# A change to a kernel

A Trainium2 kernel in raw Bass. Each change is traced through the code before it is run; then its result is given, and at the end why.

## The inputs

From the reference program:

~~~python
kernel_name = 'mk_cond_resid_d2_seqx_r2_b13ec0'
~~~

The reference program's inputs, by name, type and shape:

~~~text
x: float32 [8, 1024, 512]
cond_512: float32 [8, 256]
L0_cond_weight: float32 [512, 512]
L0_cond_bias: float32 [512]
L0_cond_affine_w: float32 [512, 256]
L0_cond_affine_b: float32 [512]
L1_cond_k_aff_w: float32 [512, 256]
L1_cond_k_aff_b: float32 [512]
L1_cond_k_w: float32 [512, 512]
L1_cond_k_b: float32 [512]
L1_cond_o_aff_w: float32 [512, 256]
L1_cond_o_aff_b: float32 [512]
L1_cond_o_w: float32 [512, 512]
L1_cond_o_b: float32 [512]
~~~

## The kernel

This version passes the check below. Lines that stand in the diff are not repeated here, as marked.

~~~python
from contextlib import ExitStack
import concourse.bass as bass
from concourse import mybir
F32 = mybir.dt.float32
F32R = mybir.dt.float32r
ALU = mybir.AluOpType
ACT = mybir.ActivationFunctionType
AX_X = mybir.AxisListType.X
P = 128
HEADS = 16
EPS = 1e-8
CLAMP = 256.0
DMA = 16
def build(nc, xT, condT, wT, affT, aff_b, lin_b, block_ones, token_mask, head_diag, dim_eye, outT):
    F, NT = xT.shape
    SD, B = condT.shape
    HD = F // HEADS
    KB = F // P
    SB = SD // P
    HR = P // HD
    T = 256
    N = NT // T
    PER_BATCH = NT // B // T
    TB = T // HR
    TG = P // HEADS
    NG = T // TG
    GJ = NG // HR
    NC = HEADS + HD
    SU = NG // GJ
# ... lines 30 to 35 stand in the diff
    L0, K, O = range(3)
    assert HR == 4 and TG == 8 and GJ * NC <= 512 and NG * HEADS == 512 and W == 2 * GJ
    xT_v = xT.rearrange("(k p) t -> p k t", p=P)
    outT_v = outT.rearrange("(k p) t -> p k t", p=P)
    with ExitStack() as ctx:
        def sb(name, shape, dt=F32):
            return ctx.enter_context(nc.sbuf_tensor(name, [P] + shape, dt))
        def ps(name, shape):
            return ctx.enter_context(nc.psum_tensor(name, [P] + shape, F32))
        def sem(name):
            return ctx.enter_context(nc.semaphore(name))
        w_hi = [sb(f"w_hi{l}", [KB, F], F32R) for l in range(3)]
        w_lo = [sb(f"w_lo{l}", [KB, F], F32R) for l in range(3)]
        style = [sb(f"style{l}", [KB, B]) for l in range(3)]
        style_sq = [sb(f"style_sq{l}", [KB, B]) for l in range(3)]
        demod = [sb(f"demod{l}", [KB, B]) for l in range(3)]
        norm = [sb(f"norm{l}", [KB, B]) for l in range(3)]
        affb_sb = [sb(f"affb{l}", [KB]) for l in range(3)]
        bias_sb = [sb(f"bias{l}", [KB]) for l in range(3)]
        cond_sb = sb("cond", [SB, B])
        ones_f = sb("ones_f", [P])
        ones_r = sb("ones_r", [P], F32R)
        tok_mask = sb("tok_mask", [TG])
# ... lines 59 to 68 stand in the diff
        mx = sb("mx", [NG])
        mx_hi, mx_lo = sb("mx_hi", [NG], F32R), sb("mx_lo", [NG], F32R)
        md_hi, md_lo = sb("md_hi", [NG, HEADS], F32R), sb("md_lo", [NG, HEADS], F32R)
        ex = sb("ex", [NG, HEADS])
        ex_hi, ex_lo = sb("ex_hi", [NG, HEADS], F32R), sb("ex_lo", [NG, HEADS], F32R)
        rcp = sb("rcp", [NG, HEADS])
        err = sb("err", [NG, HEADS])
        prob = sb("prob", [NG, HEADS])
# ... lines 77 to 103 stand in the diff
        a_xhi, v_xlo = sem("a_xhi"), sem("v_xlo")
        v_clip, v_x1 = sem("v_clip"), sem("v_x1")
        a_x1hi, v_x1lo = sem("a_x1hi"), sem("v_x1lo")
        a_krhs = sem("a_krhs")
        pe_s, a_sv = sem("pe_s"), sem("a_sv")
        v_max, v_mhi, v_mlo, v_diag = sem("v_max"), sem("v_mhi"), sem("v_mlo"), sem("v_diag")
        pe_c, v_sub, a_exp = sem("pe_c"), sem("v_sub"), sem("a_exp")
        v_ehi, v_elo, pe_d = sem("v_ehi"), sem("v_elo"), sem("pe_d")
        a_ln, a_rcp, v_err, v_rcp = sem("a_ln"), sem("a_rcp"), sem("v_err"), sem("v_rcp")
        v_prob, v_pbd = sem("v_prob"), sem("v_pbd")
        pe_pv, a_y, v_yr = sem("pe_pv"), sem("a_y"), sem("v_yr")
        a_yhi, v_ylo = sem("a_yhi"), sem("v_ylo")
        v_out = sem("v_out")
        def pe_steps(i):
            def blocks(l, c):
                return [("lin", l, c, m) for m in range(KB)] if 0 <= c < N else []
# ... lines 120 to 129 stand in the diff
                    block_no[step[1:]] = len(block_no)
        def done(l, c, m):
            return block_no[(l, c, m)] + 1
        block = ctx.enter_context(nc.Block())
        @block.sync
        def _(sp):
            def load_x(c):
# ... lines 137 to 154 stand in the diff
                c = i - 1
                if 0 <= c < N:
                    if c == 0:
                        sp.wait_ge(g_zero, 1)
# ... lines 159 to 168 stand in the diff
            for b in range(2):
# ... lines 170 to 215 stand in the diff
                pe.wait_ge(ld_kbd, DMA * HR * (c + 1))
                if c == 0:
                    pe.wait_ge(v_eye, 1)
                for j in range(SU):
                    if SU * c + j >= 2:
                        pe.wait_ge(a_sv, SU * c + j - 1)
                    for q in range(GJ):
                        for u in range(2):
                            g = j * W + 2 * q + u
                            mm = pe.matmul(s_ps[64 * u:64 * u + 64, j % 2, q * NC:(q + 1) * NC],
                                           k_bd[:, :, g], k_rhs[:, :, g], start=True, stop=True)
                    mm.then_inc(pe_s, 1)
            def over_token(c, ready, hi, lo, raised):
                pe.wait_ge(ready, c + 1)
                for r in (hi, lo):
                    mm = pe.matmul(cd_ps[:, :], ones_r[:, :], r[:, :, :].rearrange("p g h -> p (g h)"),
                                   start=(r is hi), stop=(r is lo))
                mm.then_inc(raised, 1)
            def pv(c):
                pe.wait_ge(v_pbd, c + 1)
                if c == 0:
                    pe.wait_ge(v_norm, 3)
                for q in range(GJ):
                    if q % PB == 0 and c:
                        pe.wait_ge(a_y, NPB * (c - 1) + q // PB + 1)
                    for j in range(HR):
                        grp = j * GJ + q
                        mm = pe.matmul(y_ps[HD * j:HD * (j + 1), q // PB, (q % PB) * P:(q % PB + 1) * P],
                                       sv_sb[:, c % 2, grp, HEADS:NC],
# ... lines 245 to 257 stand in the diff
                    elif step[0] == "scores":
                        scores(step[1])
                    elif step[0] == "max":
                        if step[1] == 0:
                            pe.wait_ge(a_ones, 1)
                        else:
                            pe.wait_ge(v_err, step[1])
                        over_token(step[1], v_diag, md_hi, md_lo, pe_c)
                    else:
                        over_token(step[1], v_elo, ex_hi, ex_lo, pe_d)
        @block.scalar
        def _(act):
            def evacuate(l, c, m, out):
                act.wait_ge(pe_lin, done(l, c, m))
                b = c // PER_BATCH
                src = lin_ps[:, block_no[(l, c, m)] % NLB, 0:T]
                if l == O:
# ... lines 275 to 317 stand in the diff
                act.wait_ge(a_ln, c + 1)
                act.activation(rcp[:], rcp[:], ACT.Exp, scale=-1.0).then_inc(a_rcp, 1)
            def x1_hi_of(c, h):
# ... lines 321 to 335 stand in the diff
                               ACT.Copy).then_inc(a_sv, 1)
            def evacuate_y(c, k):
                if c and k == 0:
                    act.wait_ge(v_yr, c)
                act.wait_ge(pe_pv, NPB * c + k + 1)
                act.activation(y_sb[:, :, :, k * 2 * PB:(k + 1) * 2 * PB].rearrange("p h b w -> p w b h"),
                               y_ps[:, k, :].rearrange("p (w b h) -> p w b h", b=HR, h=HEADS),
                               ACT.Copy).then_inc(a_y, 1)
            def exponentials(c):
# ... lines 345 to 416 stand in the diff
            def demod_of(l):
                dve.wait_ge(pe_norm, l + 1)
                dve.tensor_scalar(norm[l][:], y_ps[:, 1, l * KB * B:(l + 1) * KB * B]
# ... lines 420 to 440 stand in the diff
                        v = dve.tensor_copy(yr_sb[HD * hr:HD * (hr + 1), :, j * TB:(j + 1) * TB],
                                            y_v[HD * j:HD * (j + 1), hr::HR, :])
# ... lines 443 to 449 stand in the diff
                dve.tensor_tensor(x1h, x1h, x_sb[:, c % 2, h * half:(h + 1) * half], ALU.add).then_inc(v_x1, 1)
            def maxima(c):
                dve.wait_ge(a_sv, SU * (c + 1))
                dve.tensor_reduce(out=mx[:], in_=sv_sb[:, c % 2, :, 0:HEADS], axis=AX_X,
                                  op=ALU.max).then_inc(v_max, 1)
                dve.wait_ge(v_max, c + 1)
                dve.tensor_copy(mx_hi[:], mx[:]).then_inc(v_mhi, 1)
                dve.wait_ge(v_mhi, c + 1)
                dve.tensor_tensor(mx_lo[:], mx[:], mx_hi[:], ALU.subtract).then_inc(v_mlo, 1)
                dve.wait_ge(v_mlo, c + 1)
                for src, dst in ((mx_hi, md_hi), (mx_lo, md_lo)):
                    v = dve.tensor_tensor(dst[:], src[:].unsqueeze(2).to_broadcast([P, NG, HEADS]),
                                          diag[:].unsqueeze(1).to_broadcast([P, NG, HEADS]), ALU.mult)
                v.then_inc(v_diag, 1)
# ... lines 464 to 470 stand in the diff
                dve.tensor_tensor(err[:], rcp[:], cd_ps[:, :].rearrange("p (g h) -> p g h", h=HEADS),
                                  ALU.mult).then_inc(v_err, 1)
                dve.wait_ge(v_err, c + 1)
                dve.scalar_tensor_tensor(out=rcp[:], in0=err[:], scalar=2.0, in1=rcp[:],
                                         op0=ALU.subtract, op1=ALU.mult).then_inc(v_rcp, 1)
                dve.wait_ge(v_rcp, c + 1)
                dve.scalar_tensor_tensor(out=prob[:], in0=rcp[:], scalar=-1.0, in1=ex[:],
                                         op0=ALU.mult, op1=ALU.mult).then_inc(v_prob, 1)
            def spread_probabilities(c):
                dve.wait_ge(v_prob, c + 1)
                dve.wait_ge(pe_pv, NPB * c)
                for t in range(TG):
                    v = dve.tensor_scalar(p_bd[:, :, t, :], prob[:], tok_mask[:, t:t + 1], None, ALU.mult)
                v.then_inc(v_pbd, 1)
            def subtract_maxima(c):
                dve.wait_ge(pe_c, c + 1)
                dve.tensor_tensor(ex[:], sv_sb[:, c % 2, :, 0:HEADS],
                                  cd_ps[:, :].rearrange("p (g h) -> p g h", h=HEADS),
                                  ALU.subtract).then_inc(v_sub, 1)
            def split_exponentials(c):
                dve.wait_ge(a_exp, c + 1)
# ... lines 492 to 537 stand in the diff
def kernel(**inputs):
    import numpy as np
    import concourse.bacc as bacc
    from concourse.bass_utils import run_bass_kernel_spmd
    x = np.asarray(inputs["x"])
    B, L, F = x.shape
    part = np.arange(P)
    cols = lambda v: np.ascontiguousarray(np.asarray(v).reshape(F // P, P).T)
    turned = lambda a: np.ascontiguousarray(np.asarray(a).T)
    arrays = {"xT": turned(x.reshape(B * L, F)), "condT": turned(inputs["cond_512"])}
    for l, (w, aw, ab, b) in enumerate(_LAYERS):
        arrays[f"wT{l}"], arrays[f"affT{l}"] = turned(inputs[w]), turned(inputs[aw])
        arrays[f"aff_b{l}"], arrays[f"lin_b{l}"] = cols(inputs[ab]), cols(inputs[b])
    HD = F // HEADS
    arrays["block_ones"] = (part[:, None] // HEADS == part[None, :] // HEADS).astype(np.float32)
    arrays["token_mask"] = (part[:, None] // HEADS == np.arange(P // HEADS)[None, :]).astype(np.float32)
    arrays["head_diag"] = (part[:, None] % HEADS == np.arange(HEADS)[None, :]).astype(np.float32)
    arrays["dim_eye"] = (part[:, None] % HD == np.arange(HD)[None, :]).astype(np.float32)
    nc = bacc.Bacc("TRN2", target_bir_lowering=False, num_devices=1)
    d = {n: nc.dram_tensor(n, a.shape, mybir.dt.from_np(a.dtype), kind="ExternalInput").ap() for n, a in arrays.items()}
    outT = nc.dram_tensor("outT", (F, B * L), F32, kind="ExternalOutput").ap()
    three = lambda n: [d[f"{n}{l}"] for l in range(3)]
    build(nc, d["xT"], d["condT"], three("wT"), three("affT"), three("aff_b"), three("lin_b"),
          d["block_ones"], d["token_mask"], d["head_diag"], d["dim_eye"], outT)
    r = run_bass_kernel_spmd(nc, [arrays], core_ids=[0])
    return np.ascontiguousarray(r.results[0]["outT"].T).reshape(B, L, F)
~~~

## The check

Each version is built for the chip and then run in the instruction-level simulator with its race detector on. The run must end, and the outputs must be finite and agree with the reference within bounds. A version can fail by a data race, a semaphore race, a deadlock, NaN or inf, wrong values, a read of memory that it has not written, or a refusal by the build. The simulator fills memory that was never written with NaN and refuses most reads of bytes that still belong to an earlier tile.

## Change 1, to the kernel above

~~~diff
--- before.py
+++ after.py
@@ -30,6 +30,8 @@
     PB = 512 // P
     NPB = GJ // PB
     W = TB // HR
+    DEPTH = 4
+    NX1 = DEPTH + 1
     NLB = 3
     GAIN = (float(SD) ** -0.5, 1.0, 1.0)
     SCALE = float(HD) ** -0.5
@@ -59,10 +61,10 @@
         diag = sb("diag", [HEADS])
         eye = sb("eye", [HD])
         x_sb = sb("x", [2, KB, T])
-        x1_sb = sb("x1", [4, KB, T])
+        x1_sb = sb("x1", [NX1, KB, T])
         x_hi, x_lo = sb("x_hi", [KB, T], F32R), sb("x_lo", [KB, T], F32R)
         x1_hi, x1_lo = sb("x1_hi", [KB, T], F32R), sb("x1_lo", [KB, T], F32R)
-        kx_sb = sb("kx", [KB, T])
+        kx_sb = sb("kx", [2, KB, T])
         k_rhs = sb("k_rhs", [NC, TB])
         k_bd = sb("k_bd", [HR * HEADS, TB])
         sv_sb = sb("sv", [2, NG, NC])
@@ -77,27 +79,28 @@
         p_bd = sb("p_bd", [NG, TG, HEADS])
         y_sb = sb("y", [HEADS, HR, W])
         yr_sb = sb("yr", [KB, T])
-        y_hi, y_lo = sb("y_hi", [KB, T], F32R), sb("y_lo", [KB, T], F32R)
+        y_hi, y_lo = sb("y_hi", [2, KB, T], F32R), sb("y_lo", [2, KB, T], F32R)
         o_sb = sb("o", [2, KB, T])
-        aff_v = [k_rhs[:, :, :].rearrange("p a b -> p (a b)")[:, l * SB * F:(l + 1) * SB * F]
-                 .rearrange("p (s f) -> p s f", s=SB) for l in range(3)]
-        pbd_flat = p_bd[:, :, :, :].rearrange("p a b c -> p (a b c)")
-        w_raw = [pbd_flat[:, 0:KB * F], pbd_flat[:, KB * F:2 * KB * F], sb("w_raw2", [KB * F])[:, :]]
-        w_raw = [w.rearrange("p (k f) -> p k f", k=KB) for w in w_raw]
-        w_sq = sb("w_sq", [KB, F])
+        def halves(t, a, b, n=2):
+            names = [f"d{d}" for d in range(len(t.shape) - 1)]
+            flat = t.rearrange(f"p {' '.join(names)} -> p ({' '.join(names)})")
+            return [flat[:, h * a * b:(h + 1) * a * b].rearrange("p (a b) -> p a b", a=a) for h in range(n)]
+        aff_v = [halves(t, SB, F, 1)[0] for t in (o_sb[:, 0], y_sb[:, :, :, :], yr_sb[:, :, :])]
+        w_raw = halves(p_bd[:, :, :, :], KB, F) + halves(sv_sb[:, :, :, :], KB, F, 1)
+        w_sq = halves(k_bd[:, :, :], KB, F, 1) + halves(x1_sb[:, 1:NX1], KB, F)
         lin_ps = ps("lin_ps", [NLB, 512])
         s_ps = ps("s_ps", [2, 512])
         cd_ps = ps("cd_ps", [512])
         y_ps = ps("y_ps", [NPB, 512])
         ld_const = [sem(f"ld_const{l}") for l in range(3)]
-        ld_small = sem("ld_small")
+        ld_first, ld_small = sem("ld_first"), sem("ld_small")
         ld_x = [sem(f"ld_x{i}") for i in range(2)]
         ld_kbd = sem("ld_kbd")
         st_o = [sem(f"st_o{i}") for i in range(2)]
         g_zero = sem("g_zero")
         v_eye = sem("v_eye")
         pe_style, v_style = sem("pe_style"), sem("v_style")
-        v_ssq, v_wsq = sem("v_ssq"), sem("v_wsq")
+        v_ssq, v_wsq, g_wsq = sem("v_ssq"), sem("v_wsq"), sem("g_wsq")
         pe_norm, v_norm, a_norm, v_demod = sem("pe_norm"), sem("v_norm"), sem("a_norm"), sem("v_demod")
         a_whi, v_wlo, a_ones = sem("a_whi"), sem("v_wlo"), sem("a_ones")
         pe_lin, a_lin = sem("pe_lin"), sem("a_lin")
@@ -120,10 +123,12 @@
             def one(step, c):
                 return [(step, c)] if 0 <= c < N else []
             l0, k, h = blocks(L0, i), blocks(K, i), KB // 2
-            return (l0 + [("setup", K)] * (i == 0) + one("sum", i - 2) + blocks(O, i - 3) + one("scores", i - 1)
-                    + k[:h] + one("pv", i - 2) + k[h:] + one("max", i - 1) + [("setup", O)] * (i == 0))
+            o = blocks(O, i - 4)
+            return (l0[:h] + one("max", i - 2) + l0[h:] + [("setup", K)] * (i == 0) + [("setup", O)] * (i == 1)
+                    + o[:1] + one("sum", i - 2) + o[1:] + k
+                    + one("scores", i - 1) + one("pv", i - 2))
         block_no = {}
-        ITER = N + 3
+        ITER = N + DEPTH
         for i in range(ITER):
             for step in pe_steps(i):
                 if step[0] == "lin":
@@ -137,18 +142,19 @@
                 if c >= 2:
                     sp.wait_ge(v_x1, 2 * (c - 1))
                 sp.dma_start(x_sb[:, c % 2], xT_v[:, :, c * T:(c + 1) * T]).then_inc(ld_x[c % 2], DMA)
-            sp.dma_start(cond_sb[:], condT.rearrange("(s p) b -> p s b", p=P)).then_inc(ld_small, DMA)
-            sp.dma_start(aff_v[0], affT[0].rearrange("(s p) f -> p s f", p=P)).then_inc(ld_small, DMA)
+            def load_affine(l, landed):
+                sp.dma_start(aff_v[l], affT[l].rearrange("(s p) f -> p s f", p=P)).then_inc(landed, DMA)
+                sp.dma_start(affb_sb[l][:], aff_b[l]).then_inc(landed, DMA)
+            sp.dma_start(cond_sb[:], condT.rearrange("(s p) b -> p s b", p=P)).then_inc(ld_first, DMA)
+            load_affine(L0, ld_first)
+            load_x(0)
+            for l in (K, O):
+                sp.dma_start(w_raw[l], wT[l].rearrange("(k p) f -> p k f", p=P)).then_inc(ld_const[l], DMA)
+                load_affine(l, ld_small)
+            for l in range(3):
+                sp.dma_start(bias_sb[l][:], lin_b[l]).then_inc(ld_small, DMA)
             for src, dst in [(block_ones, ones_f), (token_mask, tok_mask), (head_diag, diag), (dim_eye, eye)]:
                 sp.dma_start(dst[:], src).then_inc(ld_small, DMA)
-            for l in range(3):
-                sp.dma_start(affb_sb[l][:], aff_b[l]).then_inc(ld_small, DMA)
-                sp.dma_start(bias_sb[l][:], lin_b[l]).then_inc(ld_small, DMA)
-            for l in (1, 2):
-                sp.dma_start(aff_v[l], affT[l].rearrange("(s p) f -> p s f", p=P)).then_inc(ld_small, DMA)
-            load_x(0)
-            for l in (1, 2):
-                sp.dma_start(w_raw[l], wT[l].rearrange("(k p) f -> p k f", p=P)).then_inc(ld_const[l], DMA)
             for i in range(ITER):
                 if i + 1 < N:
                     load_x(i + 1)
@@ -159,10 +165,10 @@
                     else:
                         sp.wait_ge(pe_s, SU * c)
                     for tb in range(HR):
-                        sp.wait_ge(a_krhs, HR * c + tb + 1)
+                        sp.wait_ge(a_krhs, 2 * (HR * c + tb + 1))
                         sp.dma_start(k_bd[HD * tb:HD * (tb + 1), tb * HEADS:(tb + 1) * HEADS, :],
                                      k_rhs[HD * tb:HD * (tb + 1), 0:HEADS, :]).then_inc(ld_kbd, DMA)
-                c = i - 3
+                c = i - 4
                 if 0 <= c < N:
                     sp.wait_ge(v_out, 2 * (c + 1))
                     sp.dma_start(outT_v[:, :, c * T:(c + 1) * T], o_sb[:, c % 2]).then_inc(st_o[c % 2], DMA)
@@ -170,46 +176,54 @@
                 sp.wait_ge(st_o[b], DMA * len(range(b, N, 2)))
         @block.gpsimd
         def _(pool):
+            for l in (K, O):
+                pool.wait_ge(ld_const[l], DMA)
+                pool.tensor_tensor(w_sq[l], w_raw[l], w_raw[l], ALU.mult).then_inc(g_wsq, 1)
+            pool.wait_ge(pe_norm, 1)
             pool.memset(k_bd[:, :, :], 0.0).then_inc(g_zero, 1)
         @block.tensor
         def _(pe):
-            operands = {L0: (x_hi, x_lo), K: (x1_hi, x1_lo), O: (y_hi, y_lo)}
+            operands = {L0: (x_hi, x_lo), K: (x1_hi, x1_lo)}
             split = {L0: (a_xhi, v_xlo), K: (a_x1hi, v_x1lo), O: (a_yhi, v_ylo)}
             def linear(l, c, m):
                 n = block_no[(l, c, m)]
                 if m == 0:
-                    pe.wait_ge(split[l][0], (c + 1) * (2 if l == K else 1))
-                    pe.wait_ge(split[l][1], (c + 1) * (2 if l == K else 1))
+                    pe.wait_ge(split[l][0], 2 * (c + 1))
+                    pe.wait_ge(split[l][1], 2 * (c + 1))
                     if c == 0:
                         pe.wait_ge(a_whi, l + 1)
                         pe.wait_ge(v_wlo, l + 1)
                 if n >= NLB:
                     pe.wait_ge(a_lin, n - NLB + 1)
-                hi, lo = operands[l]
+                hi, lo = (y_hi[:, c % 2], y_lo[:, c % 2]) if l == O else operands[l]
                 passes = [(k, w, r) for k in range(KB)
                           for w, r in ((w_hi[l], hi), (w_hi[l], lo), (w_lo[l], hi))]
                 for q, (k, w, r) in enumerate(passes):
                     mm = pe.matmul(lin_ps[:, n % NLB, 0:T], w[:, k, m * P:(m + 1) * P], r[:, k, :],
                                    start=(q == 0), stop=(q == len(passes) - 1))
                 mm.then_inc(pe_lin, 1)
-            def styles():
-                pe.wait_ge(ld_small, DMA * SMALL)
-                for l in range(3):
-                    for m in range(KB):
-                        for s in range(SB):
-                            mm = pe.matmul(y_ps[:, 0, (l * KB + m) * B:(l * KB + m + 1) * B],
-                                           aff_v[l][:, s, m * P:(m + 1) * P], cond_sb[:, s, :],
-                                           start=(s == 0), stop=(s == SB - 1))
-                    mm.then_inc(pe_style, 1)
+            def styles(l):
+                pe.wait_ge(ld_first, DMA * FIRST)
+                if l:
+                    pe.wait_ge(ld_small, DMA * SMALL)
+                    pe.wait_ge(v_style, l)
+                for m in range(KB):
+                    for s in range(SB):
+                        mm = pe.matmul(y_ps[:, 0, (l * KB + m) * B:(l * KB + m + 1) * B],
+                                       aff_v[l][:, s, m * P:(m + 1) * P], cond_sb[:, s, :],
+                                       start=(s == 0), stop=(s == SB - 1))
+                mm.then_inc(pe_style, 1)
             def norms(l):
                 pe.wait_ge(v_ssq, l + 1)
-                pe.wait_ge(v_wsq, l + 1)
-                if l:
+                if l == L0:
+                    pe.wait_ge(v_wsq, 1)
+                else:
+                    pe.wait_ge(g_wsq, l)
                     pe.wait_ge(v_norm, l)
                 for m in range(KB):
                     for k in range(KB):
                         mm = pe.matmul(y_ps[:, 1, (l * KB + m) * B:(l * KB + m + 1) * B],
-                                       w_sq[:, k, m * P:(m + 1) * P], style_sq[l][:, k, :],
+                                       w_sq[l][:, k, m * P:(m + 1) * P], style_sq[l][:, k, :],
                                        start=(k == 0), stop=(k == KB - 1))
                 mm.then_inc(pe_norm, 1)
             def scores(c):
@@ -245,13 +259,14 @@
                                        p_bd[:, grp].rearrange("p t h -> p (t h)"), start=True, stop=True)
                     if q % PB == PB - 1:
                         mm.then_inc(pe_pv, 1)
-            styles()
+            styles(L0)
             norms(L0)
             for i in range(ITER):
                 for step in pe_steps(i):
                     if step[0] == "lin":
                         linear(*step[1:])
                     elif step[0] == "setup":
+                        styles(step[1])
                         norms(step[1])
                     elif step[0] == "pv":
                         pv(step[1])
@@ -275,43 +290,49 @@
                     src = src.rearrange("p (j b w) -> p j b w", j=HR, b=HR)
                 act.activation(out, src, ACT.Identity, bias=bias_sb[l][:, m:m + 1],
                                scale=demod[l][:, m, b:b + 1]).then_inc(a_lin, 1)
-            def hi_part(l, c, out, src, k0, k1, raised):
+            def hi_part(l, c, h, out, src, raised):
                 b = c // PER_BATCH
-                for k in range(k0, k1):
+                for k in range(h * KB // 2, (h + 1) * KB // 2):
                     a = act.activation(out[:, k], src[:, k], ACT.Copy, scale=style[l][:, k, b:b + 1])
                 a.then_inc(raised, 1)
-            def x_hi_of(c):
+            def x_hi_of(c, h):
                 act.wait_ge(ld_x[c % 2], DMA * (c // 2 + 1))
                 if c:
                     act.wait_ge(pe_lin, done(L0, c - 1, KB - 1))
-                hi_part(L0, c, x_hi, x_sb[:, c % 2], 0, KB, a_xhi)
+                hi_part(L0, c, h, x_hi, x_sb[:, c % 2], a_xhi)
             def layer_setup(l):
                 act.wait_ge(ld_const[l], DMA)
                 act.activation(w_hi[l][:], w_raw[l], ACT.Copy).then_inc(a_whi, 1)
             def roots(l):
                 act.wait_ge(v_norm, l + 1)
                 act.activation(norm[l][:], norm[l][:], ACT.Sqrt).then_inc(a_norm, 1)
-            def copy_k(c, tb):
-                if tb == 0:
+            def copy_k(c, part):
+                tb, h = part // 2, part % 2
+                if part == 0:
                     act.wait_ge(a_lin, done(K, c, KB - 1))
-                    if c == 0:
-                        act.wait_ge(pe_style, 3)
-                    else:
+                    if c:
                         act.wait_ge(pe_s, SU * c)
-                for hr in range(HR):
+                for hr in range(h * HR // 2, (h + 1) * HR // 2):
                     a = act.activation(k_rhs[HD * tb:HD * (tb + 1), hr:HEADS:HR, :],
-                                       kx_sb[HD * hr:HD * (hr + 1), :, tb * TB:(tb + 1) * TB], ACT.Copy)
+                                       kx_sb[HD * hr:HD * (hr + 1), c % 2, :, tb * TB:(tb + 1) * TB], ACT.Copy)
                 a.then_inc(a_krhs, 1)
             act.dma_start(w_raw[0], wT[0].rearrange("(k p) f -> p k f", p=P)).then_inc(ld_const[0], DMA)
             layer_setup(L0)
             act.wait_ge(v_style, 1)
-            x_hi_of(0)
+            x_hi_of(0, 0)
+            x_hi_of(0, 1)
+            roots(L0)
             layer_setup(K)
-            layer_setup(O)
             act.wait_ge(ld_small, DMA * SMALL)
             act.activation(ones_r[:], ones_f[:], ACT.Copy).then_inc(a_ones, 1)
-            roots(L0)
             act.wait_ge(v_demod, 1)
+            def roots_of_k(_):
+                roots(K)
+                act.wait_ge(v_demod, 2)
+            def roots_of_o(_):
+                layer_setup(O)
+                roots(O)
+                act.wait_ge(v_demod, 3)
             def guess_reciprocal(c):
                 act.wait_ge(pe_d, c + 1)
                 act.activation(rcp[:], cd_ps[:, :].rearrange("p (g h) -> p g h", h=HEADS), ACT.Ln).then_inc(a_ln, 1)
@@ -321,15 +342,18 @@
                 if c and h == 0:
                     act.wait_ge(pe_lin, done(K, c - 1, KB - 1))
                 act.wait_ge(v_x1, 2 * c + h + 1)
-                hi_part(K, c, x1_hi, x1_sb[:, c % 4], h * KB // 2, (h + 1) * KB // 2, a_x1hi)
-            def y_hi_of(c):
+                hi_part(K, c, h, x1_hi, x1_sb[:, c % NX1], a_x1hi)
+            def y_hi_of(c, h):
                 act.wait_ge(v_yr, c + 1)
-                if c:
-                    act.wait_ge(pe_lin, done(O, c - 1, KB - 1))
-                hi_part(O, c, y_hi, yr_sb, 0, KB, a_yhi)
+                if c >= 2:
+                    act.wait_ge(pe_lin, done(O, c - 2, KB - 1))
+                hi_part(O, c, h, y_hi[:, c % 2], yr_sb, a_yhi)
             def evacuate_scores(c, j):
                 if c >= 2 and j == 0:
                     act.wait_ge(pe_pv, NPB * (c - 1))
+                if c == 0 and j == 0:
+                    act.wait_ge(v_wlo, 3)
+                    act.wait_ge(g_wsq, 2)
                 act.wait_ge(pe_s, SU * c + j + 1)
                 act.activation(sv_sb[:, c % 2, j * GJ:(j + 1) * GJ, :],
                                s_ps[:, j % 2, 0:GJ * NC].rearrange("p (g n) -> p g n", n=NC),
@@ -345,72 +369,67 @@
                 act.wait_ge(v_sub, c + 1)
                 act.activation(ex[:], ex[:], ACT.Exp, scale=SCALE).then_inc(a_exp, 1)
             for i in range(ITER):
-                c0, c1, c2, c3 = (i - s if 0 <= i - s < N else None for s in range(4))
-                if c1 is not None:
-                    copy_k(c1, 1)
-                if c0 is not None and c0 >= 4:
-                    act.wait_ge(v_out, 2 * (c0 - 3))
-                for m in range(KB):
-                    if c0 is not None:
-                        evacuate(L0, c0, m, x1_sb[:, c0 % 4, m])
-                    if c3 is not None and m == 0:
-                        y_hi_of(c3)
-                    if c1 is not None and m in (1, 2):
-                        copy_k(c1, m + 1)
-                if c2 is not None:
-                    guess_reciprocal(c2)
+                c0, c1, c2, c3, c4 = range(i, i - 5, -1)
+                if 5 <= i < N:
+                    act.wait_ge(v_out, 2 * (i - 4))
+                if i in (1, 3):
+                    act.wait_ge(pe_norm, 2 if i == 1 else 3)
+                def l0_out(c, m):
+                    evacuate(L0, c, m, x1_sb[:, c % NX1, m])
+                def k_out(c, m):
+                    if m == 0 and c >= 2:
+                        act.wait_ge(a_krhs, 2 * HR * (c - 1))
+                    evacuate(K, c, m, kx_sb[:, c % 2, m])
+                def o_out(c, m):
+                    if m == 0 and c >= 2:
+                        act.wait_ge(st_o[c % 2], DMA * (c // 2))
+                    evacuate(O, c, m, o_sb[:, c % 2, m].rearrange("p (b j w) -> p j b w", b=HR, j=HR))
+                order = [
+                    (c0, l0_out, 0), (c1, copy_k, 2), (c0, l0_out, 1), (c1, copy_k, 3), (c0, l0_out, 2),
+                    (c2, exponentials), (c0, l0_out, 3), (c0, x1_hi_of, 0),
+                    (c4, o_out, 0), (c0, x1_hi_of, 1), (c2, guess_reciprocal), (c4, o_out, 1),
+                    (c1, copy_k, 4), (c4, o_out, 2), (c1, copy_k, 5), (c4, o_out, 3), (c1, copy_k, 6),
+                    (0 - i, roots_of_k), (1 - i if i else -1, roots_of_o),
+                    (c0, k_out, 0), (c1, copy_k, 7), (c0, k_out, 1), (c0, k_out, 2), (c0, k_out, 3),
+                    (i + 1, x_hi_of, 0), (c1, evacuate_scores, 0), (i + 1, x_hi_of, 1),
+                    (c1, evacuate_scores, 1), (c3, y_hi_of, 0), (c1, evacuate_scores, 2), (c3, y_hi_of, 1),
+                    (c1, evacuate_scores, 3), (c2, evacuate_y, 0), (c0, copy_k, 0), (c2, evacuate_y, 1),
+                    (c0, copy_k, 1)]
                 if i == 0:
-                    roots(K)
-                    act.wait_ge(v_demod, 2)
-                if c3 is not None and c3 >= 2:
-                    act.wait_ge(st_o[c3 % 2], DMA * (c3 // 2))
-                for m in range(KB):
-                    if c3 is not None:
-                        evacuate(O, c3, m, o_sb[:, c3 % 2, m].rearrange("p (b j w) -> p j b w", b=HR, j=HR))
-                    if c0 is not None and m < 2:
-                        x1_hi_of(c0, m)
-                for j in range(SU):
-                    if c1 is not None:
-                        evacuate_scores(c1, j)
-                    if i + 1 < N and j == 1:
-                        x_hi_of(i + 1)
-                for m in range(KB):
-                    if c0 is not None:
-                        evacuate(K, c0, m, kx_sb[:, m])
-                    if c2 is not None and m == KB // 2 - 1:
-                        for k in range(NPB):
-                            evacuate_y(c2, k)
-                if i == 0:
-                    roots(O)
-                    act.wait_ge(v_demod, 3)
-                if c0 is not None:
-                    copy_k(c0, 0)
-                if c1 is not None:
-                    exponentials(c1)
+                    at = order.index((c0, k_out, 0))
+                    order[at:at] = [(1, x_hi_of, 0), (1, x_hi_of, 1)]
+                    order = [o for n, o in enumerate(order) if n < at + 2 or o[1] is not x_hi_of]
+                if i >= N:
+                    order = [(c1, copy_k, p) for p in range(2, 2 * HR)] + [
+                        (c2, exponentials), (c4, o_out, 0), (c2, guess_reciprocal), (c4, o_out, 1), (c4, o_out, 2),
+                        (c4, o_out, 3), (c3, y_hi_of, 0), (c3, y_hi_of, 1)] + [
+                        (c1, evacuate_scores, j) for j in range(SU)] + [(c2, evacuate_y, 0), (c2, evacuate_y, 1)]
+                for c, step, *args in order:
+                    if 0 <= c < N:
+                        step(c, *args)
         @block.vector
         def _(dve):
-            def lo_part(l, c, out, src, hi, k0, k1, raised):
+            def lo_part(l, c, h, out, src, hi, made, raised):
                 b = c // PER_BATCH
-                for k in range(k0, k1):
+                dve.wait_ge(made, 2 * c + h + 1)
+                for k in range(h * KB // 2, (h + 1) * KB // 2):
                     v = dve.scalar_tensor_tensor(out=out[:, k], in0=src[:, k], scalar=style[l][:, k, b:b + 1],
                                                  in1=hi[:, k], op0=ALU.mult, op1=ALU.subtract)
                 v.then_inc(raised, 1)
-            def x_lo_of(c):
-                dve.wait_ge(a_xhi, c + 1)
-                lo_part(L0, c, x_lo, x_sb[:, c % 2], x_hi, 0, KB, v_xlo)
+            def x_lo_of(c, h):
+                lo_part(L0, c, h, x_lo, x_sb[:, c % 2], x_hi, a_xhi, v_xlo)
+            def x1_lo_of(c, h):
+                lo_part(K, c, h, x1_lo, x1_sb[:, c % NX1], x1_hi, a_x1hi, v_x1lo)
+            def y_lo_of(c, h):
+                lo_part(O, c, h, y_lo[:, c % 2], yr_sb, y_hi[:, c % 2], a_yhi, v_ylo)
             def style_of(l):
-                dve.wait_ge(pe_style, 3)
+                dve.wait_ge(pe_style, l + 1)
                 dve.scalar_tensor_tensor(
                     out=style[l][:], in0=y_ps[:, 0, l * KB * B:(l + 1) * KB * B].rearrange("p (k b) -> p k b", b=B),
                     scalar=GAIN[l], in1=affb_sb[l][:].unsqueeze(2).to_broadcast([P, KB, B]),
                     op0=ALU.mult, op1=ALU.add).then_inc(v_style, 1)
                 dve.wait_ge(v_style, l + 1)
                 dve.tensor_tensor(style_sq[l][:], style[l][:], style[l][:], ALU.mult).then_inc(v_ssq, 1)
-            def squares(l):
-                dve.wait_ge(ld_const[l], DMA)
-                if l:
-                    dve.wait_ge(pe_norm, l)
-                dve.tensor_tensor(w_sq[:], w_raw[l], w_raw[l], ALU.mult).then_inc(v_wsq, 1)
             def weights_lo(l):
                 dve.wait_ge(a_whi, l + 1)
                 dve.tensor_tensor(w_lo[l][:], w_raw[l], w_hi[l][:], ALU.subtract).then_inc(v_wlo, 1)
@@ -420,21 +439,23 @@
                                   .rearrange("p (k b) -> p k b", b=B), EPS, None, ALU.add).then_inc(v_norm, 1)
                 dve.wait_ge(a_norm, l + 1)
                 dve.reciprocal(demod[l][:], norm[l][:]).then_inc(v_demod, 1)
+            dve.wait_ge(ld_const[L0], DMA)
+            dve.tensor_tensor(w_sq[L0], w_raw[L0], w_raw[L0], ALU.mult).then_inc(v_wsq, 1)
+            dve.wait_ge(ld_first, DMA * FIRST)
+            style_of(L0)
+            weights_lo(L0)
+            x_lo_of(0, 0)
+            x_lo_of(0, 1)
+            demod_of(L0)
+            weights_lo(K)
             dve.wait_ge(ld_small, DMA * SMALL)
-            for l in range(3):
-                style_of(l)
-            squares(L0)
-            weights_lo(L0)
-            x_lo_of(0)
-            demod_of(L0)
-            squares(K)
-            weights_lo(K)
-            dve.wait_ge(v_style, 3)
             dve.tensor_copy(k_rhs[:, HEADS:NC, :], eye[:].unsqueeze(2).to_broadcast([P, HD, TB])).then_inc(v_eye, 1)
-            def copy_y(c, tiles):
+            style_of(K)
+            def copy_y(c, h):
+                tiles = range(h * HR // 2, (h + 1) * HR // 2)
                 dve.wait_ge(a_y, NPB * (c + 1))
                 if c:
-                    dve.wait_ge(a_yhi, c)
+                    dve.wait_ge(a_yhi, 2 * c)
                 y_v = y_sb[:, :, :, :].rearrange("p h b w -> p h (b w)")
                 for j in tiles:
                     for hr in range(HR):
@@ -443,7 +464,7 @@
                 if HR - 1 in tiles:
                     v.then_inc(v_yr, 1)
             def make_x1(c, h):
-                x1h = x1_sb[:, c % 4, h * half:(h + 1) * half]
+                x1h = x1_sb[:, c % NX1, h * half:(h + 1) * half]
                 dve.wait_ge(a_lin, done(L0, c, (h + 1) * half - 1))
                 dve.tensor_scalar(x1h, x1h, CLAMP, -CLAMP, ALU.min, ALU.max).then_inc(v_clip, 1)
                 dve.wait_ge(v_clip, 2 * c + h + 1)
@@ -464,7 +485,7 @@
             def finish(c, h):
                 oh = o_sb[:, c % 2, h * half:(h + 1) * half]
                 dve.wait_ge(a_lin, done(O, c, (h + 1) * half - 1))
-                dve.tensor_tensor(oh, oh, x1_sb[:, c % 4, h * half:(h + 1) * half], ALU.add).then_inc(v_out, 1)
+                dve.tensor_tensor(oh, oh, x1_sb[:, c % NX1, h * half:(h + 1) * half], ALU.add).then_inc(v_out, 1)
             half = KB // 2
             def refine_reciprocal(c):
                 dve.wait_ge(a_rcp, c + 1)
@@ -492,46 +513,29 @@
                 dve.tensor_copy(ex_hi[:], ex[:]).then_inc(v_ehi, 1)
                 dve.wait_ge(v_ehi, c + 1)
                 dve.tensor_tensor(ex_lo[:], ex[:], ex_hi[:], ALU.subtract).then_inc(v_elo, 1)
+            def demod_of_k(_):
+                demod_of(K)
+            def demod_of_o(_):
+                style_of(O)
+                weights_lo(O)
+                demod_of(O)
             for i in range(ITER):
-                c0, c1, c2, c3 = (i - s if 0 <= i - s < N else None for s in range(4))
-                if c2 is not None:
-                    split_exponentials(c2)
-                if c0 is not None:
-                    make_x1(c0, 0)
-                if c3 is not None:
-                    dve.wait_ge(a_yhi, c3 + 1)
-                    lo_part(O, c3, y_lo, yr_sb, y_hi, 0, KB, v_ylo)
-                if c0 is not None:
-                    make_x1(c0, 1)
-                    if i == 0:
-                        demod_of(K)
-                        squares(O)
-                        weights_lo(O)
-                if c2 is not None:
-                    refine_reciprocal(c2)
-                if c3 is not None:
-                    finish(c3, 0)
-                if c0 is not None:
-                    for h in range(2):
-                        dve.wait_ge(a_x1hi, 2 * c0 + h + 1)
-                        lo_part(K, c0, x1_lo, x1_sb[:, c0 % 4], x1_hi, h * half, (h + 1) * half, v_x1lo)
-                if c3 is not None:
-                    finish(c3, 1)
-                if c2 is not None:
-                    spread_probabilities(c2)
-                if i + 1 < N:
-                    x_lo_of(i + 1)
-                if c1 is not None:
-                    maxima(c1)
-                if i == 0:
-                    demod_of(O)
-                if c2 is not None:
-                    copy_y(c2, range(HR // 2))
-                if c1 is not None:
-                    subtract_maxima(c1)
-                if c2 is not None:
-                    copy_y(c2, range(HR // 2, HR))
-SMALL = 14
+                c0, c1, c2, c3, c4 = range(i, i - 5, -1)
+                order = [
+                    (c2, subtract_maxima), (c0, make_x1, 0), (c2, split_exponentials), (c0, make_x1, 1),
+                    (c3, copy_y, 0), (c0, x1_lo_of, 0), (c0, x1_lo_of, 1),
+                    (0 - i, demod_of_k), (1 - i if i else -1, demod_of_o),
+                    (c2, refine_reciprocal), (c4, finish, 0), (c2, spread_probabilities), (c4, finish, 1),
+                    (c3, copy_y, 1), (i + 1, x_lo_of, 0), (i + 1, x_lo_of, 1),
+                    (c3, y_lo_of, 0), (c3, y_lo_of, 1), (c1, maxima)]
+                if i >= N:
+                    order = [(c2, subtract_maxima), (c2, split_exponentials), (c3, copy_y, 0),
+                             (c2, refine_reciprocal), (c2, spread_probabilities), (c3, copy_y, 1),
+                             (c4, finish, 0), (c4, finish, 1), (c3, y_lo_of, 0), (c3, y_lo_of, 1), (c1, maxima)]
+                for c, step, *args in order:
+                    if 0 <= c < N:
+                        step(c, *args)
+FIRST, SMALL = 3, 11
 _LAYERS = (("L0_cond_weight", "L0_cond_affine_w", "L0_cond_affine_b", "L0_cond_bias"),
            ("L1_cond_k_w", "L1_cond_k_aff_w", "L1_cond_k_aff_b", "L1_cond_k_b"),
            ("L1_cond_o_w", "L1_cond_o_aff_w", "L1_cond_o_aff_b", "L1_cond_o_b"))
~~~

### Trace

1. Hunks in order.
- Constants: `DEPTH = 4`, `NX1 = 5`.
- Buffers: `x1` gets 5 slots; `kx`, `y_hi`, `y_lo` get 2. `aff_v` now aliases `o_sb[:, 0]`, `y_sb`, `yr_sb`. `w_raw` aliases `p_bd` (L0, K) and `sv_sb` (O). `w_sq` aliases `k_bd` (L0) and `x1_sb[:, 1:5]` (K, O). New semaphores `ld_first`, `g_wsq`.
- `pe_steps` is reordered, O lags by 4, `ITER = N + 4`.
- SP: loads split over `ld_first` and `ld_small`, `a_krhs` doubled, store at `i - 4`.
- Pool: squares for K and O, memset behind `pe_norm`.
- PE: `styles(l)` per layer, `norms` waits on `g_wsq`.
- ACT and DVE: halves, order tables; `squares` removed; `FIRST, SMALL = 3, 11`.

2. Shapes. HR=4 gives HD=32, F=512, KB=4, TB=64, NG=32, GJ=8, NC=48, W=16, SU=4, NPB=2. The old view put three `SB * F` pieces in 48·64=3072 elements, so `SB * F` ≤ 1024. `o_sb[:, 0]`, `yr_sb` and `y_sb` hold 1024 each, which suffices. `KB * F`=2048. `p_bd` has 4096 elements (two halves), `sv_sb` 3072, `k_bd` 4096, and `x1_sb[:, 1:5]` 4096, so K takes slots 1–2 and O slots 3–4. Every view fits.

3. Space in KiB per partition. Added: `x1` +4, `kx` +4, `y_hi`/`y_lo` +8. Removed: `w_raw2` 8, `w_sq` 8. The net change is 0.

4. Load counts. `ld_first`: cond, aff, affb = 3. `ld_small`: 2·2 + 3 + 4 = 11. Both waits are for the full totals, so no partial count can meet them.

5. Pool legality. `tensor_tensor(w_sq[l], w_raw[l], w_raw[l])` uses fp32 SBUF operands only, after `ld_const[l]`. The memset of `k_bd` waits `pe_norm >= 1`, which is the last read of `w_sq[L0]`. The first `k_bd` DMA waits `g_zero`. No Pool instruction reads another's output.

6. Aliases of `x1`. Does `l0_out(1, ·)` overwrite `w_sq[K]` early? `if i in (1, 3): act.wait_ge(pe_norm, 2 if i == 1 else 3)` holds slot 1 until `norms(K)` ends and slot 3 until `norms(O)` ends. `norms(K)` waits `g_wsq >= 1`, so Pool's write comes first as well. Slots 2 and 4 come later on ACT. PE raises `pe_norm` 2 in i=0 and needs only `a_lin` counts from ACT's i=0 for it, so this is no cycle.

7. Aliases of `sv_sb` and `p_bd`. `w_raw[O]` is read by Pool, by `layer_setup(O)` and by `weights_lo(O)`. `evacuate_scores(0, 0)` waits `v_wlo >= 3` and `g_wsq >= 2`, and `v_wlo` 3 follows `a_whi >= 3`. `p_bd` is first written in `spread_probabilities(0)`, which descends from `a_sv` and therefore from the same waits; `g_wsq` 2 follows 1, and DVE has passed `a_whi >= 3`. Both aliases are ordered.

8. Aliases of `aff_v`. `styles(K)` and `styles(O)` read `y_sb` and `yr_sb` in i=0 and i=1. `evacuate_y(0, 0)` waits `pe_pv >= 1`, raised by a later matmul, and the Trainium skill, "TensorE: Matmul & The Clock Gate", states that matmuls complete in program order. `yr_sb` and `o_sb` are written later still, behind `a_y` and `pe_lin`. `k_rhs` is no longer aliased, so dropping `pe_style >= 3` and `v_style >= 3` before its writes loses nothing.

9. PSUM banks of `y_ps`. Bank 0: `style_of(l)` waits `pe_style >= l + 1`, and `styles(l)` waits `v_style >= l` before writing the bank again. Bank 1: `norms(l)` waits `v_norm >= l`. `pv(0)` waits `v_norm >= 3`, which follows `style_of(O)` through `v_ssq` and `pe_norm`. Reader and writer never share a bank unguarded.

10. Setup order, deadlock test. At i=0 DVE runs `style_of(K)` before the loop; it needs PE past `l0` blocks 0–3. Block 3 waits `a_lin >= 1`, from ACT `l0_out(0, 0)`, which follows `v_demod >= 1` and `ld_small` (also covering `bias_sb`). `demod_of(L0)` precedes, so all are met. Then ACT `x1_hi_of(0, ·)` needs `make_x1`, `roots_of_k` needs `v_norm` 2 from `demod_of_k` after `x1_lo_of(0, ·)`, and `norms(K)` needs `v_ssq` 2. At i=1, `demod_of_o` runs `style_of(O)` (`pe_style` 3 after `l0` of tile 1), then `weights_lo(O)` needing `a_whi` 3. ACT reaches `roots_of_o` after `copy_k(0, 2..6)` and `x1_hi_of(1, ·)`, needing `v_x1` 4, which DVE gives earlier. The entry `0 - i` is negative after i=0, and `1 - i if i else -1` is 0 only at i=1. No cycle forms.

11. The i=0 reorder. `x_hi_of(1, ·)` is inserted before `k_out(0, 0)` and the later copies are filtered by identity, leaving `x1_hi_of` in place. It waits `ld_x[1]` and `done(L0, 0, 3)`. `a_xhi` reaches 4, matching `2 * c + h + 1` in `lo_part`.

12. Middle trip, block order. PE: L0 0,1, max(i−2), L0 2,3, O0, sum, O1–3, K0–3, scores, pv. ACT evacuates L0 0–3, O 0–3, K 0–3, the same order as `block_no`. L0 2 and 3 need evacuations of K3(i−1) and L0 0, both earlier on ACT. `exponentials(c2)` needs `v_sub`, which needs `pe_c` from max, which waits `v_diag` (end of DVE's previous trip) and `v_err`. Sum needs `v_elo`, second-stage DVE work before `make_x1(·, 1)`. K0 needs `x1_lo_of(c0, 1)`, which precedes `refine_reciprocal`. `scores` needs `copy_k(c1, 7)`, issued after `k_out(0)`, and K0–2 need only O evacuations. The chain runs forward.

13. `a_krhs` counts. Parts 0,1 of c come at the end of trip c, 2–7 in trip c+1: 8 per tile in order. SP waits 2, 4, 6, 8 for c=0. `k_out(c, 0)` waits `8(c − 1)`, the end of tile c−2's reads of `kx[c % 2]`. Part 0 waits `pe_s >= 4c`, after `scores(c − 1)` and its DMAs.

14. Reuse. `ex`: `subtract_maxima(c)` opens the trip after `spread_probabilities(c − 1)` waited `v_prob`. `cd_ps`: sum follows `v_elo`, hence `v_sub`. `md_hi`: `maxima(c1)` comes after `pe_c` for c2. `yr_sb`: `copy_y` waits `a_yhi >= 2c`; DVE's `y_lo_of(c − 1)` reads finish before the self-waits in the `maxima` or `split_exponentials` between. At c3=N−1 neither stands between, but `a_y >= 2N` descends from `v_pbd` of tile N−1, issued before `y_lo_of(N − 2)` in trip N+1; there only DVE queue order separates read and later write, which the Trainium skill, "PSUM — Partial Sum Buffer", calls strict FIFO. It warns of same-engine read-after-write, not this direction, yet this remains the thinnest ordering.

15. Slots. `x1` slot c%5 at i=5 waits `v_out >= 2`, the finish of tile 0. `y_hi[c % 2]` waits `done(O, c − 2, 3)`, and `y_lo` follows via `a_yhi`; the earlier `y_lo_of(c − 2)` precedes `v_ylo` and that block. `o_out` waits `st_o`. Stores wait `2(c + 1)`, last at i=N+3.

16. Tail, i ≥ N. `finish(c4)` needs O evacuations, which ACT issues before `y_hi_of(c3)`. `y_hi_of` needs `copy_y(c3, 1)`, which precedes `finish`. No cycle.

17. Weighing. No certain fault appears. The riskiest new access is the write of `sv_sb` over `w_raw[O]`, closed by `act.wait_ge(v_wlo, 3)` and `act.wait_ge(g_wsq, 2)`. A possible report is the tail write of `yr_sb` in step 14. The forecast is a pass.

Verdict before the run: it passes the check (chance of passing: 62 in 100).

### Result

The version failed with a data race.

~~~text
RaceCondition: Single-core race (core 0)
WRITE(yr) without proper synchronization with prior op READ(yr) which is DVE instruction #1686, but this WRITE is only synchronized with DVE instructions through #1683.
Prior Instruction I-14727 : DVE TensorScalarPtr wait:S[a_yhi]>=61 out=[dt.float32r@y_lo_set:[[2048, 128], [1, 256]]] in=[dt.float32@yr_set:[[1024, 128], [1, 256]], dt.float32@style2_set+7:[[32, 128], [1, 1]], dt.float32r@y_hi_set:[[2048, 128], [1, 256]]] op0=AluOpType.mult reverse0=False op1=AluOpType.subtract reverse1=False apply_transpose=False is_tensor_scalar_addr=False is_scalar_tensor_tensor=True is_tensor_tensor_scan=False negate_second_output=False 
Current Instruction I-14734 : DVE TensorCopy wait:S[a_yhi]>=62 out=[dt.float32@yr_set:[[1024, 32], [256, 4], [1, 64]]] in=[dt.float32@y_set:[[1024, 32], [256, 4], [1, 64]]] 
~~~

## Trying a fix

Step 14 found this: prior wait 61 = 2·30 + 0 + 1 marks `y_lo_of(30, 0)`; current wait 62 = 2·31 marks `copy_y(31, 0)`, reusing `yr`. The repair can wait on DVE's `v_ylo`; `a_yhi` counts ACT's reads only. In `copy_y` it guards both halves.

~~~diff
--- before.py
+++ after.py
@@ -457,4 +457,5 @@
                 if c:
                     dve.wait_ge(a_yhi, 2 * c)
+                    dve.wait_ge(v_ylo, 2 * c)
                 y_v = y_sb[:, :, :, :].rearrange("p h b w -> p h (b w)")
                 for j in tiles:
~~~

Each `y_lo_of` half raises `v_ylo` once, on its last read of `yr_sb`, so 2·c covers all reads of tile c − 1 before `copy_y(c, ·)`. Those reads are issued one trip earlier on DVE, so no wait cycle forms. No buffer or count changes. Other DVE reuses in the tail, such as `ex` and `prob`, have self-waits between. The remaining risk is a later fault in the last trips, or wrong values, that this stop hid. Chance of passing: 88 in 100.

The patched version passed the check.

The run confirms that `dve.wait_ge(v_ylo, 2 * c)` ends the race and that no later fault was hidden behind it; the patched version was not run on a chip. The wait cures the fault: it reaches the last read of `yr_sb`. It gives up only a back-to-back start of `copy_y` behind `y_lo_of` in the tail. A self-wait on `v_ylo` at the end of `y_lo_of(c, 1)` would serve too.

## Why change 1 failed

The rule that decides the case comes from the message: queue order on DVE does not count, and a semaphore chain or an explicit drain must cover the read.

In the original kernel `refine_reciprocal(c2)`, with self-waits on `v_err` and `v_rcp`, always stood between the `lo_part` for O and `copy_y(c2, ·)`.

Harm on a chip is unsettled (not run). The Trainium skill, "VectorE: DVE Perf Modes", says an instruction that is not held starts early, but its measurements there are of read-after-write.

The trace in hindsight. Step 14 found the pair and let it go: "there only DVE queue order separates read and later write". It took the skill's "strict FIFO" as enough and leaned on "It warns of same-engine read-after-write, not this direction", which closes on the absence of a rule. FIFO describes the queue and does not say that a read has finished; the message asks for more.

The printed tail list showed the gap. At c3 = N−1 the entries for `c2` and, one trip earlier, `c1` fail `0 <= c < N`, so no wait on any path covers the read, on every schedule. The `dve.wait_ge(a_yhi, 2 * c)` in `copy_y` guards ACT's read of `yr_sb`, with no counterpart for DVE's own read until the patched version.

Step 17's "No certain fault appears" was false: it called the report "possible" when it was certain.

To carry over. When a raw Bass pipeline is reordered so that a buffer's overwrite is ordered after its same-engine read only by self-waits in unrelated steps, run the tail trips where those steps are skipped. If neither a semaphore chain nor an explicit drain then covers the read, expect the race detector to report it.
